# A change to a kernel

A Trainium2 kernel in raw Bass. Each change is traced through the code before it is run; then its result is given, and at the end why.

## The inputs

From the reference program:

~~~python
kernel_name = 'mk_macaron_d1_jaxref_r8_b83ca2'
~~~

The reference program's inputs, by name, type and shape:

~~~text
L0_attn_x: float32 [2, 1024, 256]
L0_attn_wq: float32 [256, 16, 128]
L0_attn_wk: float32 [256, 16, 128]
L0_attn_wv: float32 [256, 16, 128]
L0_attn_wo: float32 [16, 128, 256]
L0_ffn_gate_w: float32 [8, 256]
L0_ffn_w_up: float32 [704, 256]
L0_ffn_w_gate: float32 [704, 256]
L0_ffn_w_down: float32 [256, 704]
L0_ffn_up_A: float32 [8, 16, 256]
L0_ffn_up_B: float32 [8, 704, 16]
L0_ffn_gate_A: float32 [8, 16, 256]
L0_ffn_gate_B: float32 [8, 704, 16]
L0_ffn_down_A: float32 [8, 16, 704]
L0_ffn_down_B: float32 [8, 256, 16]
~~~

## The kernel

This version passes the check below. Parts that the changes do not touch are left out, as marked.

~~~python
from contextlib import ExitStack
import numpy as np
import concourse.bass as bass
from concourse import mybir
ALU = mybir.AluOpType
ACT = mybir.ActivationFunctionType
AX = mybir.AxisListType
F32 = mybir.dt.float32
F32R = mybir.dt.float32r
BF16 = mybir.dt.bfloat16
U32 = mybir.dt.uint32
I32 = mybir.dt.int32
ds = bass.ds
P = 128
BATCH, SEQ, D = 2, 1024, 256
TOKENS = BATCH * SEQ
TILES = TOKENS // P
SEQ_TILES = SEQ // P
KT = D // P
CHUNK = 512
CHUNKS = TOKENS // CHUNK
CT = CHUNK // P
HEADS, HD = 16, 128
PAIRS = HEADS // 2
EXPERTS, RANK, HIDDEN = 8, 16, 704
ER = EXPERTS * RANK
FULL = HIDDEN // P
TAIL = HIDDEN - FULL * P
HT = FULL + 1
ALPHA = 2.0
EPS = 1e-5
SCALE = 1.0 / float(np.sqrt(np.float32(HD)))
MASKED = -1e30
HUGE = 3.0e38
BASE_TILES = 2 * FULL + 1
LORA_TILES = 2 * FULL + 2
OFF_A = 0
OFF_ROUTE = OFF_A + KT * 2 * ER
OFF_BASE = OFF_ROUTE + KT * EXPERTS
OFF_LORA = OFF_BASE + KT * BASE_TILES * P
OFF_DOWN_A = OFF_LORA + LORA_TILES * P
OFF_DOWN = OFF_DOWN_A + HT * ER
OFF_DOWN_B = OFF_DOWN + HT * D
FFN_COLS = OFF_DOWN_B + D
PIECES = 10
PIECE = FFN_COLS // PIECES
assert PIECE * PIECES == FFN_COLS
MASK_ROWS = 4 * EXPERTS
EX_M1, EX_CM1, EX_M2, EX_CM2, EX_C1, EX_C2 = range(6)
EX_COLS = 6 * P
RAW = max(PIECE, EX_COLS)
BU, BG, L0, L1, D1, D2, OUT0, OUT1 = range(8)
T_BANK, PV_BANK, MISC_BANK = 4, 6, 7
UNITS = 4
STEPS = UNITS * SEQ_TILES
DRAIN_STEPS = 4
T_LAG, PV_LAG = 2, 3
GROUPS_AT = [0, 1, 2, 3, 4, 6, 8, 10]
UNIT_GROUPS = 12
KINDS = ["v", "k", "q", "o"]
RAW_OF = {"v": 0, "k": 0, "q": 1, "o": 2}
def tile_groups(i):
    first = 1 - i % 2
    out = []
    while first <= i + 1 - i % 2:
        n = min(4, i + 2 - i % 2 - first)
        out.append((first, n))
        first += n
    return out
def build(nc, x_in, ffn_w, expand_w, attn_w, rope_w, out):
    with ExitStack() as ctx:
        def sem(name):
            return ctx.enter_context(nc.semaphore(name))
        def sbuf(stack, name, shape, dt=F32):
            return stack.enter_context(nc.sbuf_tensor(name, shape, dt))
        x_sb = sbuf(ctx, "x_sb", [P, TILES, D])
# ... lines 77 to 85 left out
        ps = ctx.enter_context(nc.psum_tensor("ps", [P, 8, 512], F32))
# ... lines 87 to 196 left out
        proj_done = sem("proj_done")
# ... lines 198 to 211 left out
        turned = sem("turned")
        pT_high = sem("pT_high")
        pT_ready = sem("pT_ready")
        pv_done = sem("pv_done")
        o_high = sem("o_high")
        o_ready = sem("o_ready")
        y_done = sem("y_done")
        y_added = sem("y_added")
        stored = sem("stored")
        def need(eng, semaphore, count):
            if not isinstance(count, int) or count > 0:
                eng.wait_ge(semaphore, count)
        def low(eng, dst, src, high):
            return eng.tensor_tensor(dst, src, high.bitcast(F32), ALU.subtract)
        def chunk_tiles(c):
            return x_sb[:, ds(CT * c, CT), :]
        def chunk_cols(c):
            return ds(CHUNK * c, CHUNK)
        def w_a(w, kt, gate):
            at = OFF_A + kt * 2 * ER + gate * ER
            return w[:, at:at + ER]
        def w_route(w, kt):
            at = OFF_ROUTE + kt * EXPERTS
            return w[:, at:at + EXPERTS]
        def w_base(w, kt, tile):
            at = OFF_BASE + (kt * BASE_TILES + tile) * P
            return w[:, at:at + P]
        def w_lora(w, tile):
            at = OFF_LORA + tile * P
            return w[:, at:at + P]
        def w_down_a(w, m):
            at = OFF_DOWN_A + m * ER
            return w[:, at:at + ER]
        def w_down(w, m):
            at = OFF_DOWN + m * D
            return w[:, at:at + D]
        def w_down_b(w):
            return w[:, OFF_DOWN_B:OFF_DOWN_B + D]
        def unit_of(t):
            return t // SEQ_TILES, t % SEQ_TILES
        def tile_at(p, t):
            return (p, t) if t >= 0 else (p - 1, t + STEPS)
        def groups_before(p, t):
            u, i = unit_of(t)
            return UNITS * UNIT_GROUPS * p + UNIT_GROUPS * u + GROUPS_AT[i]
        def groups_through(p, t):
            return groups_before(p, t) + len(tile_groups(t % SEQ_TILES))
        def side_work(p, t, last):
            if t >= STEPS:
                return None
            u, i = unit_of(t)
            k = i // 2
            if i % 2 == 0:
                if u == UNITS - 1 and last:
                    return None
                return "proj", (u + 1) % UNITS, 4 * (UNITS * p + u + 1) + k, k
            if u % 2 == 1:
                if u == UNITS - 1 and last:
                    return None
                return "v", (u // 2 + 1) % 2, 4 * (2 * p + u // 2 + 1) + k, k
            return None
        def chunk_of_step(p, t, first):
            q, s = tile_at(p, t - PV_LAG)
            if s % 2 == 0 or (first and t < PV_LAG) or s >= STEPS:
                return None
            u, i = unit_of(s)
            c = i // 2
            return u, c, 16 * q + 4 * u + c, q, s
        def out_of_step(p, t, first):
            q, s = tile_at(p, t - PV_LAG - 1)
            if s % 2 == 0 or (first and t < PV_LAG + 1) or s >= STEPS:
                return None
            u, i = unit_of(s)
            if u % 2 == 0:
                return None
            return u // 2, i // 2, 4 * (2 * q + u // 2) + i // 2
        def score_view(slot, i):
            n = P * (i + 1)
            if n <= 512:
                return ps[:, 2 * slot:2 * slot + 1, 0:n], 1, n
            return ps[:, 2 * slot:2 * slot + 2, 0:n // 2], 2, n // 2
        block = ctx.enter_context(nc.Block())
        @block.sync
        def _(sp):
            def load_ffn(f):
                for n in range(PIECES + 1):
                    if n >= 2:
                        sp.wait_ge(w_ready, PIECES * f + n - 1)
                    src = ffn_w[:, n * PIECE:(n + 1) * PIECE] if n < PIECES else expand_w
                    sp.dma_start(raw[:, n % 2, 0:src.shape[1]], src).then_inc(raw_loaded[n % 2], 16)
# ... lines 302 to 318 left out
            with sp.Fori(1, PAIRS) as p:
                load_pair(p)
            sp.wait_ge(y_added, 8 * PAIRS)
            load_ffn(1)
            with sp.Fori(0, CHUNKS) as c:
# ... lines 324 to 327 left out
        def _(pool):
# ... lines 329 to 337 left out
            def layer_norm(n):
                pool.wait_ge(ln_var, n + 1)
                pool.tensor_tensor(rstd[:], var_eps[:], minus_half[:], ALU.pow).then_inc(ln_rstd, 1)
# ... lines 341 to 369 left out
            def ffn(f):
                for c in range(CHUNKS):
                    layer_norm(8 * f + c)
                router(f)
                ffn_chunk(4 * f, 0, f, True)
                with pool.Fori(1, CHUNKS) as c:
                    ffn_chunk(c + 4 * f, c, f, False)
                if f == 0:
                    layer_norm(2 * CHUNKS - 1)
            def rope_sin(index, ch):
                pool.wait_ge(proj_swapped, index + 1)
                need(pool, proj_rot, index)
                pool.tensor_tensor(rot_sin[:], swapped[:], rope[:, 1, 512 * ch:512 * ch + 512], ALU.mult)\
                    .then_inc(proj_sin, 1)
            def rope_low(index, u, k):
                pool.wait_ge(proj_high, index + 1)
                h, l = ((kT_h, kT_l), (qT_h, qT_l))[k % 2]
                cols = slice(512 * (k // 2), 512 * (k // 2) + 512)
                low(pool, l[:, u % 2, cols], rot[:, k % 2], h[:, u % 2, cols]).then_inc(proj_ready, 1)
            def attention(p, first, last):
                for t in range(STEPS + (DRAIN_STEPS if last else 0)):
                    q, s = tile_at(p, t - 1)
                    if s < STEPS and not (first and t == 0):
                        n = P * (s % SEQ_TILES + 1)
                        pool.wait_ge(inv_done, STEPS * q + s + 1)
                        pool.nop(nofuse=True)
                        pool.tensor_scalar(probs[s % 4][:, 0:n], probs[s % 4][:, 0:n], inv_sum[:, s % 4:s % 4 + 1], 1.0,
                                           ALU.mult, ALU.mult).then_inc(probs_ready, 1)
                    side = side_work(p, t, last)
                    if side and side[0] == "proj":
                        rope_sin(side[2], side[3] // 2)
                        rope_low(side[2], side[1], side[3])
            ffn(0)
            pool.wait_ge(xn_turned, KT * 2 * CHUNKS)
            for i in range(2):
                pool.memset(pT_h[i][:, 0, 0:P].bitcast(F32), 0.0)
                last_zero = pool.memset(pT_l[i][:, 0, 0:P].bitcast(F32), 0.0)
            last_zero.then_inc(zeroed, 1)
            pool.wait_ge(rope_loaded, 16)
            for k in range(4):
                rope_sin(k, k // 2)
# ... lines 411 to 417 left out
        def _(act):
            def split_ffn(f, n):
                act.wait_ge(raw_loaded[n % 2], 16 * ((PIECES // 2 + 1 - n % 2) * f + n // 2 + 1))
                dst = w_h[:, n * PIECE:(n + 1) * PIECE] if n < PIECES else expand[:].rearrange("p a b -> p (a b)")
                act.activation(dst, raw[:, n % 2, 0:dst.shape[1]], ACT.Copy).then_inc(w_high, 1)
            def layer_norm_high(n, c):
                for kt in range(KT):
                    act.wait_ge(xn_turned, KT * n + (kt + 1))
                    act.activation(xnT_h[:, kt, chunk_cols(c)], ps[:, OUT0 + kt, :], ACT.Copy)\
                        .then_inc(xn_high, 1)
            def ffn_chunk(g, c, f, first):
                act.wait_ge(mask_turned, g + 1)
                act.activation(maskT_h[:], ps[:, BU, :], ACT.Copy).then_inc(mask_high, 1)
                for e, bank in ((EX_M1, BG), (EX_M2, D1), (EX_C1, BG), (EX_C2, BU)):
                    act.wait_ge(spread_done, 6 * g + e + 1)
                    act.activation(spread[:, e], ps[:, bank, :], ACT.Copy).then_inc(spread_act, 1)
                for s in range(4):
                    act.wait_ge(um_raw, 4 * g + s + 1)
                    act.activation(um_h[:, s], (up_act, hid)[s % 2][:, s // 2], ACT.Copy).then_inc(um_high, 1)
                for m in range(HT):
                    rows = P if m < FULL else TAIL
# ... lines 439 to 441 left out
                    else:
                        need(act, up_summed, 12 * g)
                    act.activation(base_up[0:rows, m % 2], ps[0:rows, BU, :], ACT.Copy).then_inc(base_up_kept, 1)
                    for j in range(2):
                        act.wait_ge(up_summed, 12 * g + 2 * m + j + 1)
# ... lines 447 to 449 left out
                        act.wait_ge(hid_done, 12 * g + 2 * m + j + 1)
                        act.activation(hid_h[0:rows, m % 2, j], hid[0:rows, j], ACT.Copy).then_inc(hid_high, 1)
                    act.wait_ge(mixed_done, 6 * g + m + 1)
                    act.activation(mixed_h[0:rows, m % 2], mixed[0:rows], ACT.Copy).then_inc(mixed_high, 1)
                act.wait_ge(dm_raw, g + 1)
                act.activation(dm_h[:], base_gate[:, 0], ACT.Copy).then_inc(dm_high, 1)
            def ffn(f):
                for c in range(CHUNKS):
                    for n in range(3 * c, min(3 * c + 3, PIECES + 1)):
                        split_ffn(f, n)
                    layer_norm_high(8 * f + c, c)
                for b in range(BATCH):
                    act.wait_ge(route_chain, 10 * (2 * f + b) + 5)
                    act.activation(route[:], route[:], ACT.Exp).then_inc(route_exp, 1)
                ffn_chunk(4 * f, 0, f, True)
                with act.Fori(1, CHUNKS) as c:
                    ffn_chunk(c + 4 * f, c, f, False)
                if f == 0:
                    layer_norm_high(2 * CHUNKS - 1, CHUNKS - 1)
            def split_pair(kind, p):
                act.wait_ge(wa_loaded[kind], 16 * (p + 1))
                if kind in "qk":
                    need(act, proj_done, 16 * p)
                elif kind == "v":
                    need(act, v_done, 8 * p)
                else:
                    need(act, y_done, 8 * p)
                act.activation(wa_h[kind][:].rearrange("p a b -> p (a b)"), w_raw[RAW_OF[kind]][:], ACT.Copy)\
                    .then_inc(wa_high[kind], 1)
            def swap_halves(index):
                act.wait_ge(proj_done, index + 1)
                need(act, proj_sin, index)
                act.activation(swapped[0:64], ps[64:128, MISC_BANK, :], ACT.Copy)
                act.activation(swapped[64:128], ps[0:64, MISC_BANK, :], ACT.Copy).then_inc(proj_swapped, 1)
            def rope_high(index, u, k):
                act.wait_ge(proj_rot, index + 1)
                h = (kT_h, qT_h)[k % 2]
                act.activation(h[:, u % 2, 512 * (k // 2):512 * (k // 2) + 512], rot[:, k % 2], ACT.Copy)\
                    .then_inc(proj_high, 1)
            def value_high(index, b, k):
                act.wait_ge(v_done, index + 1)
                act.activation(v_h[:, b, 2 * k:2 * k + 2, :].rearrange("p a b -> p (a b)"), ps[:, MISC_BANK, :],
                               ACT.Copy).then_inc(v_high, 1)
            def attention(p, first, last):
                for t in range(STEPS + (DRAIN_STEPS if last else 0)):
                    u, i = unit_of(t)
                    if t < STEPS:
                        s_view, a, n = score_view(t % 2, i)
                        act.wait_ge(max_done, STEPS * p + t + 1)
                        if not (first and t < 4):
                            act.wait_ge(turned, groups_through(*tile_at(p, t - 4)))
                        act.activation(probs[t % 4][:, 0:a * n].rearrange("p (a n) -> p a n", a=a), s_view, ACT.Exp,
                                       bias=neg_max[:, t % 4:t % 4 + 1], scale=-1.0,
                                       accum_out=row_sum[:, t % 4:t % 4 + 1]).then_inc(exp_done, 1)
                    side = side_work(p, t, last)
                    if side and side[0] == "proj":
                        swap_halves(side[2])
                    elif side:
                        value_high(side[2], side[1], side[3])
                    if not (first and t < T_LAG) and t - T_LAG < STEPS:
                        q, s = tile_at(p, t - T_LAG)
                        i2 = s % SEQ_TILES
                        half = P * (i2 % 2)
                        for n, (slot, count) in enumerate(tile_groups(i2)):
                            act.wait_ge(turned, groups_before(q, s) + n + 1)
                            bank = T_BANK + (GROUPS_AT[i2] + n) % 2
                            act.activation(pT_h[i2 // 2 % 2][:, slot:slot + count, half:half + P],
                                           ps[:, bank, 0:P * count].rearrange("p (a b) -> p a b", a=count),
                                           ACT.Copy).then_inc(pT_high, 1)
                    if side and side[0] == "proj":
                        rope_high(side[2], side[1], side[3])
                    chunk = chunk_of_step(p, t, first)
                    if chunk:
                        u2, c2, index, _, _ = chunk
                        dst = oA_h[:, 256 * c2:256 * c2 + 256] if u2 % 2 == 0 else oB_h[:, c2 % 2]
                        act.wait_ge(pv_done, index + 1)
                        act.activation(dst, ps[:, PV_BANK, 0:256], ACT.Copy).then_inc(o_high, 1)
                    if t == 4 and not first:
                        split_pair("o", p)
                    if t == 17 and not last:
                        split_pair("v", p + 1)
                    if t == 23 and not last:
                        split_pair("k", p + 1)
                        split_pair("q", p + 1)
            ffn(0)
            for kind in KINDS:
                split_pair(kind, 0)
            for k in range(4):
                swap_halves(k)
                rope_high(k, 0, k)
            for k in range(4):
                value_high(k, 0, k)
# ... lines 542 to 547 left out
        def _(dve):
            def split_ffn(f, n):
                dve.wait_ge(w_high, (PIECES + 1) * f + n + 1)
                at = slice(n * PIECE, (n + 1) * PIECE)
                low(dve, w_l[:, at], raw[:, n % 2, 0:PIECE], w_h[:, at]).then_inc(w_ready, 1)
            def layer_norm(n, c):
                for tt in range(CT):
# ... lines 555 to 561 left out
                dve.wait_ge(ln_aggr, n + 1)
                dve.tensor_scalar(var_eps[:], mean_var[:, :, 1], EPS, None, ALU.add).then_inc(ln_var, 1)
                dve.wait_ge(ln_rstd, n + 1)
                need(dve, xn_turned, KT * n)
# ... lines 566 to 569 left out
            def layer_norm_low(n, c):
                for kt in range(KT):
                    dve.wait_ge(xn_high, KT * n + (kt + 1))
                    low(dve, xnT_l[:, kt, chunk_cols(c)], ps[:, OUT0 + kt, :], xnT_h[:, kt, chunk_cols(c)])\
                        .then_inc(xnT_ready, 1)
# ... lines 575 to 577 left out
                def link(ins):
                    steps[0] += 1
                    ins.then_inc(route_chain, 1)
                    dve.wait_ge(route_chain, steps[0])
# ... lines 582 to 613 left out
            def update_x(g, c, f):
                for k in range(2):
                    dve.wait_ge(out_done, 2 * g + (k + 1))
                    tiles = x_sb[:, ds(CT * c + 2 * k, 2), :].rearrange("p a d -> p (a d)")
                    dve.scalar_tensor_tensor(out=tiles, in0=ps[:, OUT0 + k, :], scalar=0.5, in1=tiles,
                                             op0=ALU.mult, op1=ALU.add).then_inc(x_updated, 1)
            def ffn_chunk(g, c, f, first):
                need(dve, mask_turned, g)
                dve.tensor_copy(cm_pad[:, :, 0:MASK_ROWS], cm[:, ds(CT * c, CT), :]).then_inc(cm_padded, 1)
                dve.wait_ge(mask_high, g + 1)
                low(dve, maskT_l[:], ps[:, BU, :], maskT_h[:]).then_inc(mask_ready, 1)
                if not first:
                    update_x(g - 1, c - 1, f)
                for e, bank in ((EX_CM1, BU), (EX_CM2, D2)):
                    dve.wait_ge(spread_done, 6 * g + e + 1)
                    dve.tensor_copy(spread[:, e], ps[:, bank, :]).then_inc(spread_dve, 1)
                dve.wait_ge(low_rank, 2 * g + 2)
                dve.wait_ge(spread_dve, 2 * g + 2)
                dve.wait_ge(spread_act, 4 * g + 2)
                for s, (bank, e) in enumerate(((L0, EX_M1), (L1, EX_CM1), (L0, EX_M2), (L1, EX_CM2))):
                    dst = (up_act, hid)[s % 2][:, s // 2]
                    dve.tensor_tensor(dst, ps[:, bank, :], spread[:, e], ALU.mult).then_inc(um_raw, 1)
                for s in range(2):
                    dve.wait_ge(um_high, 4 * g + s + 1)
                    low(dve, um_l[:, s], (up_act, hid)[s][:, 0], um_h[:, s]).then_inc(um_ready1, 1)
                for m in range(HT):
                    rows = P if m < FULL else TAIL
# ... lines 641 to 649 left out
                    for j in range(2):
# ... lines 651 to 656 left out
                        dve.wait_ge(lora_done, n)
                        dve.tensor_tensor(up_act[0:rows, j], up_src, base_up[0:rows, m % 2], ALU.add).then_inc(up_summed, 1)
                        if m < FULL:
                            dve.wait_ge(lora_done, n + 1)
                        dve.wait_ge(base_gate_kept, 12 * g + 2 * m + j + 1)
                        need(dve, hid_ready, 12 * g + 2 * m + j - 1)
                        if m > 0:
                            dve.wait_ge(mixed_done, 6 * g + m)
                        dve.tensor_tensor(hid[0:rows, j], gate_src, base_gate[0:rows, j], ALU.add).then_inc(gate_summed, 1)
                        dve.wait_ge(up_act_done, 12 * g + 2 * m + j + 1)
                        dve.wait_ge(gate_summed, 12 * g + 2 * m + j + 1)
# ... lines 668 to 671 left out
                    dve.wait_ge(hid_done, 12 * g + 2 * m + 2)
                    dve.tensor_tensor(mixed[0:rows], hid[0:rows, 0], hid[0:rows, 1], ALU.add).then_inc(mixed_done, 1)
                    if m == 0 and f == 0 and not first:
                        dve.wait_ge(x_updated, 2 * g)
# ... lines 676 to 681 left out
                dve.wait_ge(dm_parts, g + 1)
                dve.tensor_tensor(base_gate[:, 0], base_gate[:, 0], base_gate[:, 1], ALU.add).then_inc(dm_raw, 1)
                dve.wait_ge(dm_high, g + 1)
                low(dve, dm_l[:], base_gate[:, 0], dm_h[:]).then_inc(dm_ready, 1)
            def ffn(f):
                dve.memset(cm_pad[:], 0.0)
                for c in range(CHUNKS):
                    if f == 0:
                        dve.wait_ge(x_loaded[c], 16)
                        if c == 0:
                            dve.wait_ge(consts_made, 5)
                    elif c == 0:
                        dve.wait_ge(y_added, 8 * PAIRS)
                    layer_norm(8 * f + c, c)
                    for n in range(3 * c, min(3 * c + 3, PIECES)):
                        split_ffn(f, n)
                    layer_norm_low(8 * f + c, c)
                for b in range(BATCH):
                    router(f, b)
                ffn_chunk(4 * f, 0, f, True)
                with dve.Fori(1, CHUNKS) as c:
                    ffn_chunk(c + 4 * f, c, f, False)
                update_x(4 * f + 3, CHUNKS - 1, f)
                if f == 0:
                    dve.wait_ge(x_updated, 2 * CHUNKS)
                    layer_norm(2 * CHUNKS - 1, CHUNKS - 1)
                    layer_norm_low(2 * CHUNKS - 1, CHUNKS - 1)
            def split_pair(kind, p):
                dve.wait_ge(wa_high[kind], p + 1)
                low(dve, wa_l[kind][:].rearrange("p a b -> p (a b)"), w_raw[RAW_OF[kind]][:],
                    wa_h[kind][:].rearrange("p a b -> p (a b)")).then_inc(wa_ready[kind], 1)
            def rope_cos(index, k):
                dve.wait_ge(proj_swapped, index + 1)
                need(dve, proj_ready, index - 1)
                dve.tensor_tensor(rot[:, k % 2], ps[:, MISC_BANK, :], rope[:, 0, 512 * (k // 2):512 * (k // 2) + 512],
                                  ALU.mult).then_inc(proj_cos, 1)
            def rope_sum(index, k):
                dve.wait_ge(proj_cos, index + 1)
                dve.wait_ge(proj_sin, index + 1)
                dve.tensor_tensor(rot[:, k % 2], rot[:, k % 2], rot_sin[:], ALU.add).then_inc(proj_rot, 1)
            def value_low(index, b, k):
                dve.wait_ge(v_high, index + 1)
                low(dve, v_l[:, b, 2 * k:2 * k + 2, :].rearrange("p a b -> p (a b)"), ps[:, MISC_BANK, :],
                    v_h[:, b, 2 * k:2 * k + 2, :].rearrange("p a b -> p (a b)")).then_inc(v_ready, 1)
            def attention(p, first, last):
                for t in range(STEPS + (DRAIN_STEPS if last else 0)):
                    u, i = unit_of(t)
                    if not (first and t == 0) and t - 1 < STEPS:
                        q, s = tile_at(p, t - 1)
                        dve.wait_ge(exp_done, STEPS * q + s + 1)
                        dve.reciprocal(inv_sum[:, s % 4:s % 4 + 1], row_sum[:, s % 4:s % 4 + 1]).then_inc(inv_done, 1)
                    if t < STEPS:
                        s_view, a, n = score_view(t % 2, i)
                        dve.wait_ge(scores_done, STEPS * p + t + 1)
                        dve.nop(nofuse=True)
                        dve.tensor_tensor_reduce(out=s_view, in0=s_view,
                                                 in1=causal[:, SEQ - a * n:].rearrange("p (a n) -> p a n", a=a),
                                                 scale=-SCALE, scalar=HUGE, op0=ALU.add, op1=ALU.min,
                                                 accum_out=neg_max[:, t % 4:t % 4 + 1]).then_inc(max_done, 1)
                    side = side_work(p, t, last)
                    if side and side[0] == "proj":
                        rope_cos(side[2], side[3])
                    elif side:
                        value_low(side[2], side[1], side[3])
                    if not (first and t < T_LAG) and t - T_LAG < STEPS:
                        q, s = tile_at(p, t - T_LAG)
                        i2 = s % SEQ_TILES
                        half = P * (i2 % 2)
                        for n, (slot, count) in enumerate(tile_groups(i2)):
                            dve.wait_ge(pT_high, groups_before(q, s) + n + 1)
                            bank = T_BANK + (GROUPS_AT[i2] + n) % 2
                            low(dve, pT_l[i2 // 2 % 2][:, slot:slot + count, half:half + P],
                                ps[:, bank, 0:P * count].rearrange("p (a b) -> p a b", a=count),
                                pT_h[i2 // 2 % 2][:, slot:slot + count, half:half + P]).then_inc(pT_ready, 1)
                    if side and side[0] == "proj":
                        rope_sum(side[2], side[3])
                    chunk = chunk_of_step(p, t, first)
                    if chunk:
                        u2, c2, index, _, _ = chunk
                        h, l = ((oA_h[:, 256 * c2:256 * c2 + 256], oA_l[:, 256 * c2:256 * c2 + 256]) if u2 % 2 == 0
                                else (oB_h[:, c2 % 2], oB_l[:, c2 % 2]))
                        dve.wait_ge(o_high, index + 1)
                        low(dve, l, ps[:, PV_BANK, 0:256], h).then_inc(o_ready, 1)
                    y = out_of_step(p, t, first)
                    if y:
                        b, c, index = y
                        tiles = x_sb[:, SEQ_TILES * b + 2 * c:SEQ_TILES * b + 2 * c + 2, :].rearrange("p a d -> p (a d)")
                        dve.wait_ge(y_done, index + 1)
                        need(dve, y_added, index - 3)
                        dve.tensor_tensor(tiles, ps[:, MISC_BANK, :], tiles, ALU.add).then_inc(y_added, 1)
                    if t == 4 and not first:
                        split_pair("o", p)
                    if t == 17 and not last:
                        split_pair("v", p + 1)
                    if t == 23 and not last:
                        split_pair("k", p + 1)
                        split_pair("q", p + 1)
            ffn(0)
            for kind in KINDS:
                split_pair(kind, 0)
            dve.wait_ge(rope_loaded, 16)
            for k in range(4):
                rope_cos(k, k)
                rope_sum(k, k)
            for k in range(4):
# ... lines 787 to 793 left out
        def _(pe):
            def product(dst, w, x, start, stop, skip=False):
                pe.matmul(dst, w[0], x[0], start=start, stop=False, skip_group_check=skip)
                pe.matmul(dst, w[0], x[1], start=False, stop=False, skip_group_check=skip)
                return pe.matmul(dst, w[1], x[0], start=False, stop=stop, skip_group_check=skip)
            def xnT(kt, cols):
                return xnT_h[:, kt, cols], xnT_l[:, kt, cols]
            def layer_norm(n):
                pe.wait_ge(xn_ready, n + 1)
                for kt in range(KT):
                    need(pe, xnT_ready, KT * n - (KT - 1) + kt)
                    for tt in range(CT):
                        ins = pe.transpose(ps[:, OUT0 + kt, P * tt:P * tt + P], xn[:, tt, P * kt:P * kt + P], ident[:])
                    ins.then_inc(xn_turned, 1)
# ... lines 808 to 817 left out
            def down_b(g):
                pe.wait_ge(dm_ready, g + 1)
                for tt in range(CT):
                    cols = slice(P * tt, P * tt + P)
                    ins = product(ps[:, OUT0 + tt // 2, D * (tt % 2):D * (tt % 2) + D], (dm_h[:, cols], dm_l[:, cols]),
                                  (w_down_b(w_h), w_down_b(w_l)), False, True, skip=True)
                    if tt % 2 == 1:
                        ins.then_inc(out_done, 1)
            def ffn_chunk(g, c, f, first):
# ... lines 827 to 843 left out
                for e, bank in ((EX_M1, BG), (EX_CM1, BU), (EX_M2, D1), (EX_CM2, D2), (EX_C1, BG), (EX_C2, BU)):
# ... lines 845 to 848 left out
                    pe.matmul(ps[:, bank, :], expand[:, e], maskT_h[:], start=True, stop=False)
                    pe.matmul(ps[:, bank, :], expand[:, e], maskT_l[:], start=False, stop=True).then_inc(spread_done, 1)
                def base(bank, tile):
                    for kt in range(KT):
                        ins = product(ps[:, bank, :], (w_base(w_h, kt, tile), w_base(w_l, kt, tile)), xnT(kt, cols),
                                      kt == 0, kt == KT - 1)
                    ins.then_inc(base_done, 1)
                def lora(bank, tile, s, start=True, stop=True):
                    return product(ps[:, bank, :], (w_lora(w_h, tile), w_lora(w_l, tile)), (um_h[:, s], um_l[:, s]), start, stop)
                def down_a(m, j):
                    pe.wait_ge(hid_ready, 12 * g + 2 * m + j + 1)
                    if m == 0 and j == 0:
                        pe.wait_ge(spread_act, 4 * g + 2)
                    elif m == 0:
                        pe.wait_ge(spread_dve, 2 * g + 2)
                    return product(ps[:, D1 + j, :], (w_down_a(w_h, m), w_down_a(w_l, m)),
                                   (hid_h[:, m % 2, j], hid_l[:, m % 2, j]), m == 0, m == HT - 1)
                def down(m):
                    pe.wait_ge(mixed_ready, 6 * g + m + 1)
                    if m == 0:
                        if f == 0:
                            pe.wait_ge(xnT_ready, KT * CHUNKS if first else KT * (c + 4))
                        elif first:
                            pe.wait_ge(xnT_ready, 3 * KT * CHUNKS)
# ... lines 873 to 916 left out
            def ffn(f):
                if f == 0:
                    pe.wait_ge(consts_made, 5)
                for c in range(CHUNKS):
                    layer_norm(8 * f + c)
                for b in range(BATCH):
                    router(f, b)
                pe.wait_ge(w_ready, PIECES * (f + 1))
                pe.wait_ge(w_high, (PIECES + 1) * (f + 1))
                ffn_chunk(4 * f, 0, f, True)
                with pe.Fori(1, CHUNKS) as c:
                    ffn_chunk(c + 4 * f, c, f, False)
                down_b(4 * f + 3)
                if f == 0:
                    layer_norm(2 * CHUNKS - 1)
            bank_user = [None]
            def misc_bank_free():
                if bank_user[0]:
                    kind, index = bank_user[0]
                    pe.wait_ge({"proj": proj_cos, "v": v_ready, "o": y_added}[kind], index + 1)
            def project(index, u, k):
                kind = "kq"[k % 2]
                h, l = wa_h[kind], wa_l[kind]
                head, b, at = u % 2, u // 2, 512 * (k // 2)
                cols = slice(SEQ * b + at, SEQ * b + at + 512)
                misc_bank_free()
                for kt in range(KT):
                    w = (h[:, kt, HD * head:HD * head + HD], l[:, kt, HD * head:HD * head + HD])
                    ins = product(ps[:, MISC_BANK, :], w, xnT(kt, cols), kt == 0, kt == KT - 1)
                ins.then_inc(proj_done, 1)
                bank_user[0] = "proj", index
            def values(index, b, k):
# ... lines 949 to 955 left out
                bank_user[0] = "v", index
            def side(p, t, last):
                work = side_work(p, t, last)
                if not work:
                    return
                kind, what, index, k = work
                if kind == "proj":
                    if t >= STEPS - SEQ_TILES and k < 2:
                        pe.wait_ge(wa_ready["kq"[k % 2]], p + 2)
                    project(index, what, k)
                else:
                    if t >= STEPS - SEQ_TILES and k == 0:
                        pe.wait_ge(wa_ready["v"], p + 2)
                    values(index, what, k)
            def scores(p, t, first):
                u, i = unit_of(t)
                view, a, n = score_view(t % 2, i)
                if not (first and t < 2):
                    pe.wait_ge(exp_done, STEPS * p + t - 1)
                if i % 4 == 0:
                    pe.wait_ge(proj_ready, 4 * (UNITS * p + u) + 2 + i // 2)
                for part_at in range(a):
                    cols = max(n, 256)
                    dst = ps[:, 2 * (t % 2) + part_at, 0:cols]
                    keys = slice(n * part_at, n * part_at + cols)
                    rows = slice(P * i, P * i + P)
                    ins = product(dst, (qT_h[:, u % 2, rows], qT_l[:, u % 2, rows]),
                                  (kT_h[:, u % 2, keys], kT_l[:, u % 2, keys]), True, True)
                ins.then_inc(scores_done, 1)
            def turn(q, s):
                i = s % SEQ_TILES
                pe.wait_ge(probs_ready, STEPS * q + s + 1)
                for n, (slot, count) in enumerate(tile_groups(i)):
                    need(pe, pT_ready, groups_before(q, s) + n - 1)
                    bank = T_BANK + (GROUPS_AT[i] + n) % 2
                    for k in range(count):
                        kt = 2 * (i // 2) + 1 - (slot + k)
                        ins = pe.transpose(ps[:, bank, P * k:P * k + P], probs[s % 4][:, P * kt:P * kt + P], ident[:])
                    ins.then_inc(turned, 1)
            def weigh(u, c, index, q, s, first_unit):
                pe.wait_ge(pT_ready, groups_through(q, s))
                need(pe, o_ready, index)
                if c == 0 and u % 2 == 0:
                    pe.wait_ge(v_ready, 4 * (2 * q + u // 2) + 4)
                if first_unit and c == 0:
                    pe.wait_ge(zeroed, 1)
                head, b = u % 2, u // 2
                slots = 2 * c + 2
                for slot in range(slots):
                    kt = 2 * c + 1 - slot
                    w = tuple(v[:, b, kt, HD * head:HD * head + HD] for v in (v_h, v_l))
                    ins = product(ps[:, PV_BANK, 0:256], w, (pT_h[c % 2][:, slot, :], pT_l[c % 2][:, slot, :]),
                                  slot == 0, slot == slots - 1)
                ins.then_inc(pv_done, 1)
            def project_out(b, c, index, q):
                if c == 0 and b == 0:
                    pe.wait_ge(wa_ready["o"], q + 1)
                pe.wait_ge(o_ready, 16 * q + 8 * b + 4 + c + 1)
                misc_bank_free()
                for half in range(2):
                    at = slice(256 * c + P * half, 256 * c + P * half + P)
                    for head in range(2):
                        o = ((oA_h[:, at], oA_l[:, at]) if head == 0 else
                             tuple(v[:, c % 2, P * half:P * half + P] for v in (oB_h, oB_l)))
                        ins = product(ps[:, MISC_BANK, 256 * half:256 * half + 256], o,
                                      (wa_h["o"][:, head, :], wa_l["o"][:, head, :]), head == 0, head == 1)
                ins.then_inc(y_done, 1)
                bank_user[0] = "o", index
            def attention(p, first, last):
                if not first:
                    bank_user[0] = "o", 8 * p - 3
                for t in range(STEPS + (DRAIN_STEPS if last else 0)):
                    if t < STEPS:
                        scores(p, t, first)
                    side(p, t, last)
                    if not (first and t < T_LAG) and t - T_LAG < STEPS:
                        turn(*tile_at(p, t - T_LAG))
                    chunk = chunk_of_step(p, t, first)
                    if chunk:
                        weigh(*chunk, first and t < SEQ_TILES)
                    y = out_of_step(p, t, first)
                    if y:
                        q, _ = tile_at(p, t - PV_LAG - 1)
                        project_out(*y, q)
            ffn(0)
            pe.wait_ge(xnT_ready, KT * 2 * CHUNKS)
            for kind in "kq":
                pe.wait_ge(wa_ready[kind], 1)
            for k in range(4):
                project(k, 0, k)
            pe.wait_ge(wa_ready["v"], 1)
            for k in range(4):
                values(k, 0, k)
# ... lines 1049 to 1054 left out
    def by_kt(a):
        return a.reshape(KT, P, -1).transpose(1, 0, 2)
    def padded(a):
        full = np.zeros((HT * P, a.shape[1]), a.dtype)
        full[:HIDDEN] = a
        return full.reshape(HT, P, -1).transpose(1, 0, 2)
    cut = FULL * P
# ... lines 1062 to 1082 left out
def rope_tables():
    half = HD // 2
    fraction = np.float32(2.0) * np.arange(half, dtype=np.float32) / np.float32(HD)
    timescale = np.float32(10000.0) ** fraction
    angle = np.arange(SEQ, dtype=np.float32)[None, :] / timescale[:, None].astype(np.float32)
    sin, cos = np.sin(angle), np.cos(angle)
    table = np.stack([np.concatenate([cos, cos]), np.concatenate([-sin, sin])], axis=1)
    return np.ascontiguousarray(table.astype(np.float32))
def pack_attention(wq, wk, wv, wo):
    order = np.concatenate([np.arange(0, HD, 2), np.arange(1, HD, 2)])
    def by_pair(w):
        w = w.reshape(KT, P, PAIRS, 2, HD).transpose(2, 1, 0, 3, 4)
        return w.reshape(PAIRS, P, KT * 2 * HD)
    o = wo.reshape(PAIRS, 2, HD, D).transpose(0, 2, 1, 3).reshape(PAIRS, P, 2 * D)
    return np.ascontiguousarray(np.stack([by_pair(wv), by_pair(wk[:, :, order]), by_pair(wq[:, :, order]), o], axis=1))
def kernel(**inputs):
# ... lines 1099 to 1111 left out
    args = [nc.dram_tensor(n, a.shape, mybir.dt.from_np(a.dtype), kind="ExternalInput").ap() for n, a in arrays.items()]
    out = nc.dram_tensor("out", (TOKENS, D), F32, kind="ExternalOutput").ap()
# ... lines 1114 to 1117 left out
~~~

## The check

Each version is built for the chip and then run in the instruction-level simulator with its race detector on. The run must end, and the outputs must be finite and agree with the reference within bounds. A version can fail by a data race, a semaphore race, a deadlock, NaN or inf, wrong values, a read of memory that it has not written, or a refusal by the build. The simulator fills memory that was never written with NaN and refuses most reads of bytes that still belong to an earlier tile. The race detector takes semaphore waits and drains, with what follows from them, as order. Queue order serves between TensorE's matmuls and transposes, except in the row-tile case below; on another engine it does not order a compute instruction's write after an earlier compute instruction's read, whatever the distance. It also counts as data races, when nothing orders them, two engines on one PSUM bank and 32-partition quadrant, reads included; two matmuls from different row tiles of one tiling mode into one bank and quadrant; and two Pool instructions in which different Q7 cores both read or both write the same 16 partitions, the cores being counted from each operand's start partition. A wait on an engine's compute instruction covers its earlier compute instructions. Most reads of SBUF or PSUM bytes last written under another tensor's name are refused, padding included.

## Change 1, to the kernel above

~~~diff
--- before.py
+++ after.py
@@ -53,8 +53,8 @@
 T_BANK, PV_BANK, MISC_BANK = 4, 6, 7
 UNITS = 4
 STEPS = UNITS * SEQ_TILES
-DRAIN_STEPS = 4
-T_LAG, PV_LAG = 2, 3
+T_LAG, PV_LAG, OUT_LAG = 3, 4, 6
+DRAIN_STEPS = OUT_LAG + 1
 GROUPS_AT = [0, 1, 2, 3, 4, 6, 8, 10]
 UNIT_GROUPS = 12
 KINDS = ["v", "k", "q", "o"]
@@ -270,21 +270,25 @@
                     return None
                 return "v", (u // 2 + 1) % 2, 4 * (2 * p + u // 2 + 1) + k, k
             return None
-        def chunk_of_step(p, t, first):
-            q, s = tile_at(p, t - PV_LAG)
-            if s % 2 == 0 or (first and t < PV_LAG) or s >= STEPS:
+        def rotation_before(p, t, last):
+            work = side_work(p, t - 1, last) if t % 2 == 1 else None
+            return work if work and work[0] == "proj" else None
+        def tile_of_step(p, t, lag, first):
+            q, s = tile_at(p, t - lag)
+            return None if (first and t < lag) or t - lag >= STEPS else (q, s)
+        def chunk_of_step(p, t, lag, first):
+            tile = tile_of_step(p, t, lag, first)
+            if not tile or tile[1] % 2 == 0:
                 return None
+            q, s = tile
             u, i = unit_of(s)
-            c = i // 2
-            return u, c, 16 * q + 4 * u + c, q, s
-        def out_of_step(p, t, first):
-            q, s = tile_at(p, t - PV_LAG - 1)
-            if s % 2 == 0 or (first and t < PV_LAG + 1) or s >= STEPS:
+            return u, i // 2, 16 * q + 4 * u + i // 2, q, s
+        def out_of_step(p, t, lag, first):
+            chunk = chunk_of_step(p, t, lag, first)
+            if not chunk or chunk[0] % 2 == 0:
                 return None
-            u, i = unit_of(s)
-            if u % 2 == 0:
-                return None
-            return u // 2, i // 2, 4 * (2 * q + u // 2) + i // 2
+            u, c, _, q, _ = chunk
+            return u // 2, c, 4 * (2 * q + u // 2) + c, q
         def score_view(slot, i):
             n = P * (i + 1)
             if n <= 512:
@@ -395,10 +399,12 @@
                         pool.nop(nofuse=True)
                         pool.tensor_scalar(probs[s % 4][:, 0:n], probs[s % 4][:, 0:n], inv_sum[:, s % 4:s % 4 + 1], 1.0,
                                            ALU.mult, ALU.mult).then_inc(probs_ready, 1)
+                    turn = rotation_before(p, t, last)
+                    if turn:
+                        rope_low(turn[2], turn[1], turn[3])
                     side = side_work(p, t, last)
                     if side and side[0] == "proj":
                         rope_sin(side[2], side[3] // 2)
-                        rope_low(side[2], side[1], side[3])
             ffn(0)
             pool.wait_ge(xn_turned, KT * 2 * CHUNKS)
             for i in range(2):
@@ -492,44 +498,46 @@
                                ACT.Copy).then_inc(v_high, 1)
             def attention(p, first, last):
                 for t in range(STEPS + (DRAIN_STEPS if last else 0)):
-                    u, i = unit_of(t)
+                    tile = tile_of_step(p, t, T_LAG + 1, first)
+                    if tile:
+                        q, s = tile
+                        i = s % SEQ_TILES
+                        half = P * (i % 2)
+                        for n, (slot, count) in enumerate(tile_groups(i)):
+                            act.wait_ge(turned, groups_before(q, s) + n + 1)
+                            bank = T_BANK + (GROUPS_AT[i] + n) % 2
+                            act.activation(pT_h[i // 2 % 2][:, slot:slot + count, half:half + P],
+                                           ps[:, bank, 0:P * count].rearrange("p (a b) -> p a b", a=count),
+                                           ACT.Copy).then_inc(pT_high, 1)
+                    chunk = chunk_of_step(p, t, PV_LAG + 1, first)
+                    if chunk:
+                        u, c, index, _, _ = chunk
+                        dst = oA_h[:, 256 * c:256 * c + 256] if u % 2 == 0 else oB_h[:, c % 2]
+                        act.wait_ge(pv_done, index + 1)
+                        act.activation(dst, ps[:, PV_BANK, 0:256], ACT.Copy).then_inc(o_high, 1)
                     if t < STEPS:
-                        s_view, a, n = score_view(t % 2, i)
+                        view, a, n = score_view(t % 2, t % SEQ_TILES)
                         act.wait_ge(max_done, STEPS * p + t + 1)
                         if not (first and t < 4):
                             act.wait_ge(turned, groups_through(*tile_at(p, t - 4)))
-                        act.activation(probs[t % 4][:, 0:a * n].rearrange("p (a n) -> p a n", a=a), s_view, ACT.Exp,
+                        act.activation(probs[t % 4][:, 0:a * n].rearrange("p (a n) -> p a n", a=a), view, ACT.Exp,
                                        bias=neg_max[:, t % 4:t % 4 + 1], scale=-1.0,
                                        accum_out=row_sum[:, t % 4:t % 4 + 1]).then_inc(exp_done, 1)
+                    turn = rotation_before(p, t, last)
+                    if turn:
+                        rope_high(turn[2], turn[1], turn[3])
                     side = side_work(p, t, last)
                     if side and side[0] == "proj":
                         swap_halves(side[2])
                     elif side:
                         value_high(side[2], side[1], side[3])
-                    if not (first and t < T_LAG) and t - T_LAG < STEPS:
-                        q, s = tile_at(p, t - T_LAG)
-                        i2 = s % SEQ_TILES
-                        half = P * (i2 % 2)
-                        for n, (slot, count) in enumerate(tile_groups(i2)):
-                            act.wait_ge(turned, groups_before(q, s) + n + 1)
-                            bank = T_BANK + (GROUPS_AT[i2] + n) % 2
-                            act.activation(pT_h[i2 // 2 % 2][:, slot:slot + count, half:half + P],
-                                           ps[:, bank, 0:P * count].rearrange("p (a b) -> p a b", a=count),
-                                           ACT.Copy).then_inc(pT_high, 1)
-                    if side and side[0] == "proj":
-                        rope_high(side[2], side[1], side[3])
-                    chunk = chunk_of_step(p, t, first)
-                    if chunk:
-                        u2, c2, index, _, _ = chunk
-                        dst = oA_h[:, 256 * c2:256 * c2 + 256] if u2 % 2 == 0 else oB_h[:, c2 % 2]
-                        act.wait_ge(pv_done, index + 1)
-                        act.activation(dst, ps[:, PV_BANK, 0:256], ACT.Copy).then_inc(o_high, 1)
-                    if t == 4 and not first:
+                    if t == 8 and not first:
                         split_pair("o", p)
                     if t == 17 and not last:
                         split_pair("v", p + 1)
+                    if t == 21 and not last:
+                        split_pair("k", p + 1)
                     if t == 23 and not last:
-                        split_pair("k", p + 1)
                         split_pair("q", p + 1)
             ffn(0)
             for kind in KINDS:
@@ -725,56 +733,58 @@
                     v_h[:, b, 2 * k:2 * k + 2, :].rearrange("p a b -> p (a b)")).then_inc(v_ready, 1)
             def attention(p, first, last):
                 for t in range(STEPS + (DRAIN_STEPS if last else 0)):
-                    u, i = unit_of(t)
+                    y = out_of_step(p, t, OUT_LAG + 1, first)
+                    if y:
+                        b, c, index, _ = y
+                        tiles = x_sb[:, SEQ_TILES * b + 2 * c:SEQ_TILES * b + 2 * c + 2, :].rearrange("p a d -> p (a d)")
+                        dve.wait_ge(y_done, index + 1)
+                        need(dve, y_added, index - 3)
+                        dve.tensor_tensor(tiles, ps[:, MISC_BANK, :], tiles, ALU.add).then_inc(y_added, 1)
+                    tile = tile_of_step(p, t, T_LAG + 1, first)
+                    if tile:
+                        q, s = tile
+                        i = s % SEQ_TILES
+                        half = P * (i % 2)
+                        for n, (slot, count) in enumerate(tile_groups(i)):
+                            dve.wait_ge(pT_high, groups_before(q, s) + n + 1)
+                            bank = T_BANK + (GROUPS_AT[i] + n) % 2
+                            low(dve, pT_l[i // 2 % 2][:, slot:slot + count, half:half + P],
+                                ps[:, bank, 0:P * count].rearrange("p (a b) -> p a b", a=count),
+                                pT_h[i // 2 % 2][:, slot:slot + count, half:half + P]).then_inc(pT_ready, 1)
+                    chunk = chunk_of_step(p, t, PV_LAG + 1, first)
+                    if chunk:
+                        u, c, index, _, _ = chunk
+                        h, l = ((oA_h[:, 256 * c:256 * c + 256], oA_l[:, 256 * c:256 * c + 256]) if u % 2 == 0
+                                else (oB_h[:, c % 2], oB_l[:, c % 2]))
+                        dve.wait_ge(o_high, index + 1)
+                        low(dve, l, ps[:, PV_BANK, 0:256], h).then_inc(o_ready, 1)
                     if not (first and t == 0) and t - 1 < STEPS:
                         q, s = tile_at(p, t - 1)
                         dve.wait_ge(exp_done, STEPS * q + s + 1)
                         dve.reciprocal(inv_sum[:, s % 4:s % 4 + 1], row_sum[:, s % 4:s % 4 + 1]).then_inc(inv_done, 1)
                     if t < STEPS:
-                        s_view, a, n = score_view(t % 2, i)
+                        view, a, n = score_view(t % 2, t % SEQ_TILES)
                         dve.wait_ge(scores_done, STEPS * p + t + 1)
                         dve.nop(nofuse=True)
-                        dve.tensor_tensor_reduce(out=s_view, in0=s_view,
+                        dve.tensor_tensor_reduce(out=view, in0=view,
                                                  in1=causal[:, SEQ - a * n:].rearrange("p (a n) -> p a n", a=a),
                                                  scale=-SCALE, scalar=HUGE, op0=ALU.add, op1=ALU.min,
                                                  accum_out=neg_max[:, t % 4:t % 4 + 1]).then_inc(max_done, 1)
+                    turn = rotation_before(p, t, last)
+                    if turn:
+                        rope_sum(turn[2], turn[3])
                     side = side_work(p, t, last)
                     if side and side[0] == "proj":
                         rope_cos(side[2], side[3])
                     elif side:
                         value_low(side[2], side[1], side[3])
-                    if not (first and t < T_LAG) and t - T_LAG < STEPS:
-                        q, s = tile_at(p, t - T_LAG)
-                        i2 = s % SEQ_TILES
-                        half = P * (i2 % 2)
-                        for n, (slot, count) in enumerate(tile_groups(i2)):
-                            dve.wait_ge(pT_high, groups_before(q, s) + n + 1)
-                            bank = T_BANK + (GROUPS_AT[i2] + n) % 2
-                            low(dve, pT_l[i2 // 2 % 2][:, slot:slot + count, half:half + P],
-                                ps[:, bank, 0:P * count].rearrange("p (a b) -> p a b", a=count),
-                                pT_h[i2 // 2 % 2][:, slot:slot + count, half:half + P]).then_inc(pT_ready, 1)
-                    if side and side[0] == "proj":
-                        rope_sum(side[2], side[3])
-                    chunk = chunk_of_step(p, t, first)
-                    if chunk:
-                        u2, c2, index, _, _ = chunk
-                        h, l = ((oA_h[:, 256 * c2:256 * c2 + 256], oA_l[:, 256 * c2:256 * c2 + 256]) if u2 % 2 == 0
-                                else (oB_h[:, c2 % 2], oB_l[:, c2 % 2]))
-                        dve.wait_ge(o_high, index + 1)
-                        low(dve, l, ps[:, PV_BANK, 0:256], h).then_inc(o_ready, 1)
-                    y = out_of_step(p, t, first)
-                    if y:
-                        b, c, index = y
-                        tiles = x_sb[:, SEQ_TILES * b + 2 * c:SEQ_TILES * b + 2 * c + 2, :].rearrange("p a d -> p (a d)")
-                        dve.wait_ge(y_done, index + 1)
-                        need(dve, y_added, index - 3)
-                        dve.tensor_tensor(tiles, ps[:, MISC_BANK, :], tiles, ALU.add).then_inc(y_added, 1)
-                    if t == 4 and not first:
+                    if t == 8 and not first:
                         split_pair("o", p)
                     if t == 17 and not last:
                         split_pair("v", p + 1)
+                    if t == 21 and not last:
+                        split_pair("k", p + 1)
                     if t == 23 and not last:
-                        split_pair("k", p + 1)
                         split_pair("q", p + 1)
             ffn(0)
             for kind in KINDS:
@@ -1023,20 +1033,20 @@
                 bank_user[0] = "o", index
             def attention(p, first, last):
                 if not first:
-                    bank_user[0] = "o", 8 * p - 3
+                    bank_user[0] = "o", 8 * p - 4
                 for t in range(STEPS + (DRAIN_STEPS if last else 0)):
                     if t < STEPS:
                         scores(p, t, first)
                     side(p, t, last)
-                    if not (first and t < T_LAG) and t - T_LAG < STEPS:
-                        turn(*tile_at(p, t - T_LAG))
-                    chunk = chunk_of_step(p, t, first)
+                    tile = tile_of_step(p, t, T_LAG, first)
+                    if tile:
+                        turn(*tile)
+                    chunk = chunk_of_step(p, t, PV_LAG, first)
                     if chunk:
                         weigh(*chunk, first and t < SEQ_TILES)
-                    y = out_of_step(p, t, first)
+                    y = out_of_step(p, t, OUT_LAG, first)
                     if y:
-                        q, _ = tile_at(p, t - PV_LAG - 1)
-                        project_out(*y, q)
+                        project_out(*y)
             ffn(0)
             pe.wait_ge(xnT_ready, KT * 2 * CHUNKS)
             for kind in "kq":
~~~

### Trace

**Step 1. Hunks in order.**
- Constants: `T_LAG, PV_LAG, OUT_LAG = 3, 4, 6`; `DRAIN_STEPS` becomes 7.
- Helpers: `rotation_before` and `tile_of_step` are new. `chunk_of_step` and `out_of_step` take a lag, and `out_of_step` also returns q.
- Pool: `rope_low` moves to the step after its projection.
- ACT: the `pT_h` copies (lag 4) and the `oA_h`/`oB_h` copy (lag 5) move ahead of the exp. `rope_high` moves one step later. Split "o" goes from t = 4 to t = 8, split "k" from 23 to 21, and "q" stays at 23.
- DVE: the y addition (lag 7), `pT_l` (lag 4) and `oA_l`/`oB_l` (lag 5) come first. `rope_sum` is one step later, and the splits move as on ACT.
- PE: turn at lag 3, weigh at lag 4, project_out at lag 6. The initial `bank_user` becomes `8 * p - 4`.

**Step 2. Probs slots and T banks.** Does the exp overwrite a probs slot that is still being transposed? ACT step t waits `groups_through(*tile_at(p, t - 4))`, and PE turns tile t-4 at step t-1. That wait closes it. The T banks alternate by group. PE turning tile t-3 needs `groups_before(q, s) + n - 1`, which at n = 1 means all of tile t-4. DVE does tile t-4 near the top of step t, before its `scores_done` wait, and ACT does the same, so neither waits there on PE's step t.

**Step 3. pT buffers.** The chunk with odd tile s is weighed at PE step s+4. Its buffer is next written for tile s+3 at ACT step s+7, behind `act.wait_ge(turned, ...)` of a turn issued at PE step s+6. PSUM writes of matmuls land in issue order on PE, so that wait covers the weigh. The read side waits `pT_ready` at `groups_through(q, s)`, which DVE reaches at the top of step s+4.

**Step 4. PV bank and oA/oB.** Weigh needs `o_ready` at `index`; the preceding chunk is read at DVE step s+3, before PE step s+4. `oB_h[:, c % 2]` is rewritten at ACT step s+5 after `pv_done` from PE step s+4. Its old reader, for c = 2 and 3 project_out of tile s-4, is at PE step s+2, and for c = 0 and 1 it is earlier still, so `pv_done` covers it. For oA, unit 2's chunk c is written at step 22+2c after PE step 21+2c, while its reader ran at 15+2c. No clash.

**Step 5. Rotation.** The projection is at even t and `rope_sum`, `rope_high`, `rope_low` are at t+1. Do the score waits still get their counts? Unit U at i = 0 needs 4U+2, and index 4U+1 is made ready at step 3 of unit U-1. At i = 4 it needs 4U+4, made ready at step 7 of unit U-1. The last side projection of a non-last pair is at t = 30 and its rotation at t = 31, inside the pair. `rot_sin` is guarded by `need(pool, proj_rot, index)`, and `swapped` by `proj_sin`.

**Step 6. MISC bank across pairs.** The last project_out inside a pair is at t = 31, from tile 25, which is u = 3, c = 0: index 4(2q+1) = 8q+4. With q = p-1 this is 8p-4, which equals the new constant. The y addition follows at DVE step 32, that is t = 0 of the next pair, so it does not depend on a later PE step.

**Step 7. Split "o" at t = 8.** It waits `need(act, y_done, 8 * p)`. The last project_out of pair p-1 is tile 31, at PE step 37 = t 5 of p. PE can reach that without ACT's step 8. The new weights are first used for tile 9 at t = 15, behind `wa_ready["o"]`. The loading side, `load_pair`, is left out.

**Step 8. Split "k" at t = 21.** The call is `split_pair("k", p + 1)`, whose guard is `need(act, proj_done, 16 * p)` with the argument p+1, so the count is 16p+16. `proj_done` is raised once per `project`. Indices 0 to 3 come from the prologue, and the rest from `4 * (UNITS * p + u + 1) + k`. In unit 2 (t = 16, 18, 20, 22) the indices are 16p+12 to 16p+15. For p = 0, after t = 20 the count is 15, and 16 comes only from PE step 22. So ACT, at the end of step 21, waits for PE step 22's side work. Can PE get there without ACT or DVE passing step 21?

**Step 9. PE at step 22, first pair.** `scores(p, 22)` waits `exp_done` at 21, i.e. tile 20, which ACT did at step 20; i = 6, so there is no `proj_ready` wait. Then `project(15, 3, 3)` calls `misc_bank_free()`. What is the bank's user? At PE step 21, `out_of_step(p, 21, OUT_LAG, first)` looks at tile 15, which is odd, with u = 1 and c = 3, so `project_out` runs and sets `bank_user[0] = "o", index` with index 3. Step 21 is in unit 2, so no "v" work comes with it. PE therefore waits `y_added` >= 4.

**Step 10. Who raises y_added to 4?** DVE does, in `out_of_step(p, t, OUT_LAG + 1, first)`: tile 15 at t = 22, at the top of DVE's step 22. Before that DVE must leave step 21, which ends with `split_pair("k", p + 1)`: `dve.wait_ge(wa_high[kind], p + 1)`, i.e. `wa_high["k"]` >= 2. That increment is attached to ACT's split activation of step 21, still held by `proj_done` >= 16.

The cycle is:
- ACT step 21 waits `proj_done` 16 from PE step 22;
- PE step 22 waits `y_added` 4 from DVE step 22;
- DVE step 21 waits `wa_high["k"]` 2 from ACT step 21.

Could another increment break it? `y_added` has only that producer, at 3 after tile 13 (step 20). `proj_done` is raised only in `project`, and its guard is a literal wait. PE cannot skip ahead, since the queue holds at its wait. No unseen line need be supposed. With the old t = 23, ACT and DVE would have passed step 22 first, so the change of place alone closes the loop.

**Step 11. Remaining places.** Split "q" at t = 23 needs the same count from PE step 22, which would be behind it. Split "v" at 17 needs `v_done` 8p+8; unit 1's values end at t = 15 with index 8p+7, so it is met. `DRAIN_STEPS` 7 covers tile 31's y addition at t = 38. New operands keep the same engines, memories and shapes as before.

**Step 12. Weighing.** No unordered access was found before step 21 of the first pair. The three-engine cycle in that step depends on counts, not on timing, so it is met on every schedule. The forecast is a deadlock in the first pair's attention.

Verdict before the run: it deadlocks (chance of passing: 3 in 100).

### Result

The version deadlocked.

~~~text
DeadlockException: Deadlock detected!
simulate(): machine quiescent with 25 timeline(s) still parked — deadlock:
  core 0 I-11662: parked on SemWait { wait: SyncWait { sync_type: semaphore, id: 163, ant_name: Some("wk_ready"), wait_mode: sem_ge_reg, wait_value: None, wait_reg: Some("SP_SP___fori_83_i_snap_86") }, receive_overhead_ns: 0 }
  core 0 I-1739: parked on SemWait { wait: SyncWait { sync_type: semaphore, id: 167, ant_name: Some("proj_done"), wait_mode: sem_ge_imm, wait_value: Some(16), wait_reg: None }, receive_overhead_ns: 8 }
  core 0 I-4263: parked on SemWait { wait: SyncWait { sync_type: semaphore, id: 159, ant_name: Some("wk_high"), wait_mode: sem_ge_imm, wait_value: Some(2), wait_reg: None }, receive_overhead_ns: 7 }
  core 0 I-478: parked on SemWait { wait: SyncWait { sync_type: semaphore, id: 180, ant_name: Some("inv_done"), wait_mode: sem_ge_imm, wait_value: Some(22), wait_reg: None }, receive_overhead_ns: 8 }
[cut]
~~~

## Trying a fix

Steps 8 to 10 found this fault: I-1739's `proj_done` 16 is the ACT guard, and I-4263's `wk_high` 2 is the DVE wait in the split "k" at t == 21. The split must follow step 22's y addition; t == 22 keeps it ahead of "q".

~~~diff
--- before.py
+++ after.py
@@ -536,5 +536,5 @@
                     if t == 17 and not last:
                         split_pair("v", p + 1)
-                    if t == 21 and not last:
+                    if t == 22 and not last:
                         split_pair("k", p + 1)
                     if t == 23 and not last:
@@ -783,5 +783,5 @@
                     if t == 17 and not last:
                         split_pair("v", p + 1)
-                    if t == 21 and not last:
+                    if t == 22 and not last:
                         split_pair("k", p + 1)
                     if t == 23 and not last:
~~~

DVE now raises `y_added` to 4 at the top of step 22 before waiting for the split, so PE can run project index 15. ACT's `swap_halves` already waits `proj_done` 16 in that step, so the split's guard adds no dependency. The first use of the new "k" weights stays at t = 24. What remains is a later fault in the shifted lags or the left-out loads; the recounts of buffers, banks and pair boundaries show none. Chance of passing: 88 in 100.

The patched version passed the check.

The run confirms that with both splits at t = 22 the check passes; the patched version was not run on a chip. The patch cures the deadlock and gives up one of the two steps by which "k" was advanced. "The split must follow step 22's y addition" holds only for a guard of 16: index 15 is a "q" projection, the last reader of the "k" weights is index 14, so the guard is another place to mend.

## Why change 1 failed

A semaphore wait may be moved earlier only as long as the engine that raises its last counted increment can get there without anything that stands behind the wait. This is the code's own semaphore arithmetic. Before the change both splits stood one step after the unit's last projection, so ACT and DVE had already given PE what that projection needs. A chip running these waits would hang too (not run).

The trace in hindsight. Steps 8 to 10 decided it, and the first result confirms their `proj_done` and `wk_high` edges; the `y_added` edge is not in the printed part of the message and comes from the code. Step 10 goes too far in "the change of place alone closes the loop": the new lags are needed too. Under the old lags `project_out` of tile 15 and its y addition stand in step 19, so in PE step 22 `misc_bank_free()` would wait only for `proj_cos` 15, which DVE raises in step 20, and the split at t = 21 would not close this cycle. Step 7 noted that `load_pair` is left out; the cycle does not rest on it.

To carry over. When a block with a semaphore wait is moved to an earlier step of a software pipeline, recount which step raises the last increment it waits for, and whether the engine that raises it must first get something from the engine now waiting.
